# A change to a kernel

A Trainium2 kernel in raw Bass. Each change is traced through the code before it is run; then its result is given, and at the end why.

## The inputs

From the reference program:

~~~python
kernel_name = 'mk_flamingo_gated_d1_seqx_r4_073d47'
~~~

The reference program's inputs, by name, type and shape:

~~~text
x: float32 [32, 128, 256]
ctx_1024: float32 [32, 128, 256]
g_xattn: float32 [1]
g_ffn: float32 [1]
L0_xattn_igate_w: float32 [8, 768]
L0_xattn_igate_b: float32 [8]
L0_xattn_fgate_w: float32 [8, 768]
L0_xattn_fgate_b: float32 [8]
L0_xattn_ln_scale: float32 [256]
L0_ffn_wg: float32 [256, 8]
L0_ffn_w1: float32 [8, 256, 1024]
L0_ffn_b1: float32 [8, 1024]
L0_ffn_w2: float32 [8, 1024, 256]
L0_ffn_b2: float32 [8, 256]
~~~

## The kernel

This version passes the check below. Parts that the changes do not touch are left out, as marked.

~~~python
from contextlib import ExitStack
import concourse.bass as bass
from concourse import mybir
F32 = mybir.dt.float32
F32R = mybir.dt.float32r
BF16 = mybir.dt.bfloat16
I32 = mybir.dt.int32
U32 = mybir.dt.uint32
ALU = mybir.AluOpType
ACT = mybir.ActivationFunctionType
AX_X = mybir.AxisListType.X
P = 128
# ... lines 13 to 17 left out
def flamingo_block(nc, x, ctx_in, g_xattn, g_ffn, igate_w, igate_b, fgate_w, fgate_b, ln_scale,
                   wg, w1, b1, w2, b2, out):
    B, S, D = x.shape
    HEADS = igate_w.shape[0]
    DH = D // HEADS
    DC = D // P
    E, _, HID = w1.shape
    HC = HID // P
    TOP = 2
    N = B * S
    CAP = -(-TOP * N // E)
    assert out.shape[0] == N + CAP
    assert S == P and HEADS * DH == D and CAP % P == 0 and B % 16 == 0
    GB = 4
    GROUPS = B // GB
    GW = GB * S
# ... lines 34 to 37 left out
    VW = DH + 1
    VWIN = 3 * VW
    LPAD = 96
    SLOT_TILES = CAP // P
    W = E * SLOT_TILES
# ... lines 43 to 47 left out
    a_dram = nc.dram_tensor("a_scratch", [B, HEADS, PARTS, S], BF16, kind="Internal").ap()
    m_dram = nc.dram_tensor("m_scratch", [PARTS, B, HEADS, S], BF16, kind="Internal").ap()
    xn_dram = nc.dram_tensor("xn_scratch", [N, D + E], F32, kind="Internal").ap()
    x_rows = x.rearrange("b s d -> (b s) d")
    ctx_rows = ctx_in.rearrange("b s d -> (b s) d")
    with ExitStack() as keep:
        def sb(name, shape, dt=F32, stack=keep):
            return stack.enter_context(nc.sbuf_tensor(name, shape, dt))
        def sem(name):
            return keep.enter_context(nc.semaphore(name))
        ident = sb("ident", [P, P])
# ... lines 59 to 62 left out
        w_raw2 = sb("w_raw2", [P, HC, D])
        b1_rows = sb("b1_rows", [E * HC, P])
        b1_cols = sb("b1_cols", [P, E * HC])
        b2_all = sb("b2_all", [P, E, D])
        gx = sb("gx", [P, 2])
        tanh_g = sb("tanh_g", [P, 2])
        logits = sb("logits", [P, B, E])
# ... lines 70 to 82 left out
        qT = sb("qT", [P, DC, N], stack=att)
        kT = sb("kT", [P, DC, N], stack=att)
        cell = ExitStack()
        q_rows = sb("q_rows", [P, 2, GB, D], stack=cell)
# ... lines 87 to 90 left out
        gate_rows = sb("gate_rows", [2 * HEADS, 3 * D], stack=cell)
# ... lines 92 to 96 left out
        PW = PAIR_TILES * S
        ig_p = sb("ig_p", [P, PAIR_TILES, S], stack=cell)
        fg_p = sb("fg_p", [P, PAIR_TILES, S], stack=cell)
# ... lines 100 to 104 left out
        av = sb("av", [P, PW], stack=cell)
        mv = sb("mv", [P, PW], stack=cell)
        msum = sb("msum", [P, PW], stack=cell)
        nm = sb("nm", [P, PW], stack=cell)
        res1 = sb("res1", [P, 2, PW], stack=cell)
        negm = sb("negm", [P, PW], stack=cell)
        parts = sb("parts", [P, 2, PARTS, PW], BF16, stack=cell)
        ones_row = sb("ones_row", [P, S], stack=cell)
        zero_row = sb("zero_row", [P, S], stack=cell)
        nmT = sb("nmT", [P, B * HEADS], stack=cell)
        mask_bf = sb("mask_bf", [P, 4, S], BF16, stack=cell)
        z_lhs = sb("z_lhs", [P, 4, S], BF16, stack=cell)
        z_rhs = sb("z_rhs", [P, 4, HEADS * S], BF16, stack=cell)
        k_st = sb("k_st", [P, 2, DC, 2, S], stack=cell)
        q_bd = sb("q_bd", [P, 2, DC, 4, 2, S], stack=cell)
        v_ext = sb("v_ext", [P, 2, (HEADS + 2) * VW], stack=cell)
        decay = sb("decay", [P, 2, HEADS * S], stack=cell)
        cT = sb("cT", [P, 2, HEADS * S], stack=cell)
        den = sb("den", [P, 2, HEADS], stack=cell)
        den2 = sb("den2", [P, 2, HEADS], stack=cell)
        rden = sb("rden", [P, 2, HEADS], stack=cell)
        hn = sb("hn", [P, 2, HEADS, DH], stack=cell)
        h_st = sb("h_st", [P, 2, 6], stack=cell)
        h_mv = sb("h_mv", [P, 2, 2], stack=cell)
        h_var = sb("h_var", [P, 1], stack=cell)
        h_rstd = sb("h_rstd", [P, 2, 1], stack=cell)
        h_sc = sb("h_sc", [P, 2, D], stack=cell)
        ls = sb("ls", [P, D], stack=cell)
        ls_t = sb("ls_t", [P, D], stack=cell)
# ... lines 134 to 138 left out
        xnT = sb("xnT", [P, DC, S], stack=cell)
        wg_sb = sb("wg_sb", [P, DC, E], stack=cell)
        wg_pad = sb("wg_pad", [P, DC, LPAD // E, E], stack=cell)
        gates_only = ExitStack()
        x_in = sb("x_in", [P, 2, GB, D], stack=gates_only)
        c_in = sb("c_in", [P, 2, GB, D], stack=gates_only)
        gates_only.close()
        x_c = sb("x_c", [P, 4, D], stack=cell)
        c_c = sb("c_c", [P, 4, D], stack=cell)
        x1 = sb("x1", [P, 4, D], stack=cell)
        xn = sb("xn", [P, 4, D], stack=cell)
# ... lines 150 to 173 left out
        before = rt("before", [P, TOP, E, B])
        after = rt("after", [P, E, B])
# ... lines 176 to 196 left out
        w2h = sb("w2h", [P, 2, HC, D], F32R)
        w2l = sb("w2l", [P, 2, HC, D], F32R)
        xg = sb("xg", [P, 2, UT, D + E])
# ... lines 200 to 207 left out
        y_b = sb("y_b", [P, 2, UT, D])
        y_w = sb("y_w", [P, 2, UT, D])
        ps = keep.enter_context(nc.psum_tensor("ps", [P, 8, 512], F32))
# ... lines 211 to 230 left out
        gate_done = sem("gate_done")
# ... lines 232 to 239 left out
        const_v = sem("const_v")
        pe_ld = [sem("pe_ld0"), sem("pe_ld1")]
# ... lines 242 to 246 left out
        exp_done = sem("exp_done")
# ... lines 248 to 262 left out
        xnT_done = sem("xnT_done")
        lg_ps = sem("lg_ps")
        lg_done = sem("lg_done")
        x1_st = [sem("x1_st0"), sem("x1_st1")]
        xn_st = [sem("xn_st0"), sem("xn_st1")]
        dump_st = sem("dump_st")
# ... lines 269 to 295 left out
        xh_done = sem("xh_done")
        xl_done = sem("xl_done")
        g1_ps = sem("g1_ps")
        gelu_done = sem("gelu_done")
        hh_done = sem("hh_done")
        hl_done = sem("hl_done")
        y_ps = sem("y_ps")
        yb_done = sem("yb_done")
        yw_done = sem("yw_done")
        six_done = sem("six_done")
        y_st = sem("y_st")
        MISC = 6
        A_SPLIT, M_SPLIT = 14, 15
        CONSTS = 10
        NJ = 4
        LOADS = 16 * (NJ + 3)
        LAST_LAG = 5
        def later(step, n):
            return not isinstance(step, int) or step >= n
        def last_use(m):
            return 3 if m >= 3 else m + HC - max(n for n in range(HC) if n % 3 == m)
        def live(step, n):
            return not isinstance(step, int) or 0 <= step < n
        block = keep.enter_context(nc.Block())
        @block.sync
        def _(sp):
            def load_group(g, k):
                if not isinstance(g, int) or g >= 2:
                    sp.wait_ge(kT_ps, 2 * (g - 1))
                    sp.sem_inc(waited, 1)
                sp.dma_start(c_in[:, k], ctx_rows[bass.ds(g * GW, GW)].rearrange("(b p) d -> p b d", p=P)).then_inc(c_ld[k], 16)
                if not isinstance(g, int) or g >= 2:
                    sp.wait_ge(q_done, 4 * (g - 1))
                    sp.sem_inc(waited, 1)
                sp.dma_start(x_in[:, k], x_rows[bass.ds(g * GW, GW)].rearrange("(b p) d -> p b d", p=P)).then_inc(x_ld[k], 16)
# ... lines 331 to 334 left out
            load_group(1, 1)
            sp.dma_start(gate_b[0:HEADS, :], igate_b.rearrange("(h a) -> h a", a=1)).then_inc(misc_ld, 16)
            sp.dma_start(gate_b[HEADS:2 * HEADS, :], fgate_b.rearrange("(h a) -> h a", a=1)).then_inc(misc_ld, 16)
            sp.dma_start(ls[:], ln_scale.rearrange("(a d) -> a d", a=1).broadcast_to([P, D])).then_inc(misc_ld, 16)
            sp.dma_start(gx[:, 0:1], g_xattn.rearrange("(a d) -> a d", a=1).broadcast_to([P, 1])).then_inc(misc_ld, 16)
            sp.dma_start(gx[:, 1:2], g_ffn.rearrange("(a d) -> a d", a=1).broadcast_to([P, 1])).then_inc(misc_ld, 16)
            sp.dma_start(wg_sb[:], wg.rearrange("(c p) e -> p c e", p=P)).then_inc(misc_ld, 16)
            load_group(2, 0)
            load_group(3, 1)
            for g in range(4, GROUPS):
                load_group(g, g % 2)
                if g == 5:
                    sp.wait_ge(const_v, 2)
                    sp.dma_start(out[N:N + CAP].rearrange("(p j) d -> p (j d)", p=P),
                                 q_bd[:, 1].rearrange("p c j b s -> p (c j b s)")).then_inc(dump_st, 16)
            pairs = gates_dram.rearrange("h (b s) -> b h s", s=S)
            def load_gates(t):
                for k in range(2):
                    sp.wait_ge(gate_st[k], 16 * (t + 1) * GROUPS // (2 * PAIR_TILES))
                sp.dma_start(fg_p[:, t], pairs[t * BT:(t + 1) * BT, HEADS:2 * HEADS]).then_inc(pair_ld[t], 16)
                sp.dma_start(ig_p[:, t], pairs[t * BT:(t + 1) * BT, 0:HEADS]).then_inc(pair_ld[t], 16)
            def store_parts(t):
                ts = slice(t * S, (t + 1) * S)
                sp.wait_ge(sc_v[t], A_SPLIT)
                sp.dma_start(a_dram[t * BT:(t + 1) * BT].rearrange("b h j s -> (b h) j s"), parts[:, 0, :, ts]).then_inc(part_st[t], 16)
                sp.wait_ge(sc_v[t], M_SPLIT)
                sp.dma_start(m_dram[:, t * BT:(t + 1) * BT].rearrange("j b h s -> (b h) j s"), parts[:, 1, :, ts]).then_inc(part_st[t], 16)
            def load_qk(i, r):
                pair, t = 2 * i + r, r % 2
                if later(pair, 2):
                    sp.wait_ge(s_ps, 2 * pair - 2)
                two = bass.ds(2 * pair * S, 2 * S)
                sp.dma_start(k_st[:, t], kT[:, :, two].rearrange("p c (b s) -> p c b s", s=S)).then_inc(pe_ld[t], 16)
                for j in range(NJ):
                    sp.dma_start(q_bd[j * DH:(j + 1) * DH, t, :, j],
                                 qT[j * DH:(j + 1) * DH, :, two].rearrange("p c (b s) -> p c b s", s=S)).then_inc(pe_ld[t], 16)
            def load_z(i, r):
                pair, t = 2 * i + r, r % 2
                slots = slice(2 * t, 2 * t + 2)
                sp.dma_start(z_lhs[PARTS:PARTS + KA, slots],
                             a_dram[bass.ds(2 * pair, 2)].rearrange("b h j s -> (h j) b s")).then_inc(pe_ld[t], 16)
                sp.dma_start(z_rhs[0:PARTS, slots],
                             m_dram[:, bass.ds(2 * pair, 2)].rearrange("j b h s -> j b (h s)")).then_inc(pe_ld[t], 16)
            def pair_rows(rows, pair):
                return rows[bass.ds(2 * pair * S, 2 * S)].rearrange("(b p) d -> p b d", p=P)
            def load_c(i, r):
                pair, t = 2 * i + r, r % 2
                if later(pair, 2):
                    sp.wait_ge(v_ready, 2 * pair - 2)
                sp.dma_start(c_c[:, 2 * t:2 * t + 2], pair_rows(ctx_rows, pair)).then_inc(cc_ld[t], 16)
            def load_x(i, r):
                pair, t = 2 * i + r, r % 2
                if later(pair, 2):
                    sp.wait_ge(x1_done, 2 * pair - 2)
                sp.dma_start(x_c[:, 2 * t:2 * t + 2], pair_rows(x_rows, pair)).then_inc(xc_ld[t], 16)
            def store_rows(i, r):
# ... lines 391 to 394 left out
                sp.dma_start(pair_rows(xn_dram, pair)[:, :, 0:D], xn[:, 2 * t:2 * t + 2]).then_inc(xn_st[t], 16)
            load_gates(0)
            sp.wait_ge(dump_st, 16)
# ... lines 398 to 403 left out
            sp.wait_ge(q_done, GB * GROUPS)
            sp.wait_ge(kT_ps, DC * GROUPS)
# ... lines 406 to 411 left out
            sp.wait_ge(qT_done, GROUPS)
            sp.wait_ge(kT_done, DC * GROUPS)
# ... lines 414 to 419 left out
            sp.dma_start(b2_all[:], b2.rearrange("(a e) d -> a e d", a=1).broadcast_to([P, E, D])).then_inc(w_ld, 16)
# ... lines 421 to 432 left out
            sp.dma_start(xn_dram[:, D:D + E].rearrange("(b p) e -> p b e", p=P), gw_all[:]).then_inc(gw_st, 16)
            with sp.Fori(1, E) as e:
# ... lines 435 to 437 left out
                sp.dma_start(w_raw1[:], w1[bass.ds(e, 1)].rearrange("e (c p) h -> p (e c) h", p=P)).then_inc(w_ld, 16)
                sp.wait_ge(w2h_done, e)
                sp.wait_ge(w2l_done, e)
                sp.dma_start(w_raw2[:], w2[bass.ds(e, 1)].rearrange("e (k p) d -> p (e k) d", p=P)).then_inc(w_ld, 16)
            sp.wait_ge(y_st, 16 * E * SLOT_TILES)
        @block.gpsimd
        def _(pool):
            nc.gpsimd.memset(ident[:], 0.0).then_inc(rt_c, 1)
            nc.gpsimd.memset(later_bf[:], 0.0).then_inc(rt_c, 1)
            pool.wait_ge(rt_c, 2)
            nc.gpsimd.affine_select(out=ident[:], in_=ident[:], compare_op=ALU.not_equal, fill=1.0, base=0,
# ... lines 449 to 466 left out
            nc.gpsimd.tensor_copy(ident_bf[:], ident[:]).then_inc(const_ready, 1)
# ... lines 468 to 471 left out
            nc.gpsimd.affine_select(out=mask_bf[:], in_=mask_bf[:], compare_op=ALU.is_ge, fill=MASKED, base=0,
                                    pattern=[[0, 4], [1, S]], channel_multiplier=-1).then_inc(const_ready, 1)
            nc.gpsimd.memset(z_lhs[0:PARTS], 1.0).then_inc(const_ready, 1)
            for g in range(2, 4):
                group_rstd(g, g % 2)
                for j in range(PARTS):
                    if (j < 2) == (g == 2):
                        pool.wait_ge(rt_c, 5 + j)
                        nc.gpsimd.affine_select(out=z_rhs[:, 0].rearrange("p (h s) -> p h s", h=HEADS),
                                                in_=z_rhs[:, 0].rearrange("p (h s) -> p h s", h=HEADS),
                                                compare_op=ALU.not_equal, fill=1.0, base=-(PARTS + j),
                                                pattern=[[-PARTS, HEADS], [0, S]], channel_multiplier=1).then_inc(rt_c, 1)
            with pool.Fori(2, GROUPS // 2) as i:
# ... lines 485 to 490 left out
            for e in range(E):
                nc.gpsimd.memset(rank[:, :, e:e + 1], float(E - e)).then_inc(rt_p, 1)
# ... lines 493 to 499 left out
            def head_rstd(i, r):
                b, k = 4 * i + r, r % 2
                if later(b, 1):
                    pool.wait_ge(h_rs, b)
                if later(b, 2):
# ... lines 505 to 510 left out
            def row_rstd(i, r):
                b, k = 4 * i + r, r % 2
                if later(b, 1):
                    pool.wait_ge(x_rs, b)
                if later(b, 2):
# ... lines 516 to 523 left out
                nc.gpsimd.tensor_scalar(x_bias[:, k], x_mv[:, k, 0:1], x_rstd[:, k], -1.0, ALU.mult, ALU.mult).then_inc(x_rs, 1)
# ... lines 525 to 536 left out
            pool.wait_ge(lg_done, B)
# ... lines 538 to 541 left out
            for q in range(4):
                if q == 2:
                    pool.wait_ge(gw_v, 7)
                    nc.gpsimd.tensor_tensor(gval[:], probs[:], grec[:].unsqueeze(1).broadcast_to([P, TOP, B]), ALU.mult).then_inc(gw_p, 1)
                    pool.wait_ge(gw_p, 1)
                    nc.gpsimd.tensor_scalar(gw_t[:], gval[:], tanh_g[:, 1:2], None, ALU.mult).then_inc(gw_p, 1)
                    pool.wait_ge(gw_p, 2)
                    nc.gpsimd.tensor_tensor(gw_e[:].rearrange("p k b e -> p (k b) e"), chosen[:].rearrange("p k b e -> p (k b) e"),
                                            gw_t[:].rearrange("p k b -> p (k b)").unsqueeze(2).broadcast_to([P, KT, E]),
                                            ALU.mult).then_inc(gw_p, 1)
# ... lines 552 to 554 left out
                ks = slice(q * QK, (q + 1) * QK)
                nc.gpsimd.tensor_tensor(colval[:, ks, 0], colhot[:, ks], tile1[:, ks].unsqueeze(2).broadcast_to([P, QK, W]),
                                        ALU.mult).then_inc(cv_id, 1)
# ... lines 558 to 561 left out
            pool.wait_ge(dump_st, 16)
            def gather(u, k):
# ... lines 564 to 568 left out
                nc.gpsimd.tensor_copy(g_ix[:, k], gather_idx[:, bass.ds(u * UT, UT)]).then_inc(ix_done, 1)
                pool.wait_ge(ix_done, u + 1)
                pool.sem_inc(waited, 1)
                for j in range(UT):
                    nc.gpsimd.indirect_dma_start(xg[:, k, j], None, xn_dram,
                                                 bass.IndirectOffsetOnAxis(ap=g_ix[:, k, j:j + 1], axis=0)).then_inc(xg_ld[k], 16)
            def scatter(u, k):
# ... lines 576 to 578 left out
                nc.gpsimd.tensor_copy(s_ix[:, k], scatter_idx[:, bass.ds(u * UT, UT)]).then_inc(six_done, 1)
                pool.wait_ge(six_done, u + 1)
                for j in range(UT):
                    pool.wait_ge(yw_done, UT * u + j + 1)
                    pool.sem_inc(waited, 1)
                    nc.gpsimd.indirect_dma_start(out, bass.IndirectOffsetOnAxis(ap=s_ix[:, k, j:j + 1], axis=0),
# ... lines 585 to 599 left out
        def _(act):
            def copy_kT(g):
                for c in range(DC):
                    act.wait_ge(kT_ps, DC * g + c + 1)
                    nc.scalar.copy(kT[:, c, bass.ds(g * GW, GW)], ps[:, c, :]).then_inc(kT_done, 1)
            def copy_gates(g, k):
# ... lines 606 to 608 left out
                nc.scalar.activation(gates_sb[:, k], ps[0:2 * HEADS, 4, :], ACT.Identity, bias=gate_b[:, 0:1]).then_inc(gate_done, 1)
                act.wait_ge(gate_done, g + 1)
                act.dma_start(gates_dram[:, bass.ds(g * GW, GW)], gates_sb[:, k]).then_inc(gate_st[k], 16)
            def softplus(t):
                ts = slice(t * S, (t + 1) * S)
                act.wait_ge(sc_v[t], 1)
                nc.scalar.activation(fe[:, ts], fa[:, ts], ACT.Exp).then_inc(sc_a[t], 1)
                act.wait_ge(sc_a[t], 1)
                nc.scalar.activation(fl[:, ts], fe[:, ts], ACT.Ln, bias=1.0).then_inc(sc_a[t], 1)
            def exp_max(t):
                ts = slice(t * S, (t + 1) * S)
                act.wait_ge(sc_v[t], 7)
                nc.scalar.activation(nm[:, ts], msum[:, ts], ACT.Exp, scale=-1.0).then_inc(sc_a[t], 1)
            for g in range(GROUPS):
                copy_kT(g)
                if g == 0:
                    act.wait_ge(wT_done, 1)
                    nc.scalar.copy(gate_wT[:], ps[:, 5, 0:3 * DC * 2 * HEADS].rearrange("p (c g) -> p c g", g=2 * HEADS)).then_inc(wT_copied, 1)
                    nc.scalar.copy(b1_cols[:], ps[:, 6, 0:E * HC]).then_inc(wT_copied, 1)
                    act.wait_ge(misc_ld, 16 * MISC)
                    nc.scalar.activation(tanh_g[:], gx[:], ACT.Tanh).then_inc(tg_done, 1)
                if g == GROUPS - 1:
                    softplus(0)
                if g >= 2:
                    copy_gates(g - 2, g % 2)
                if g == 4:
                    act.wait_ge(rt_c, 8)
                    for k in range(1, 4):
                        nc.scalar.copy(z_rhs[:, k], z_rhs[:, 0]).then_inc(const_ready, 1)
            copy_gates(GROUPS - 2, 0)
            exp_max(0)
            copy_gates(GROUPS - 1, 1)
            def decays(i, r):
                b, k = 4 * i + r, r % 2
                if later(b, 2):
                    act.wait_ge(cT_done, b - 1)
                act.wait_ge(z_ps, b + 1)
                nc.scalar.activation(decay[:, k], ps[:, 0:2, :].rearrange("p a b -> p (a b)"), ACT.Exp).then_inc(exp_done, 1)
            def values(i, r):
                b, k = 4 * i + r, r % 2
                if later(b, 2):
                    act.wait_ge(h_ps, b - 1)
                act.wait_ge(cc_ld[r // 2 % 2], 16 * (i + r // 4) + 16)
                nc.scalar.copy(v_ext[:, k, 0:HEADS * VW].rearrange("p (h e) -> p h e", e=VW)[:, :, 0:DH],
                                      c_c[:, r % 4].rearrange("p (h e) -> p h e", e=DH)).then_inc(v_ready, 1)
            def norm_rows(i, r):
                b, k, t = 4 * i + r, r % 2, r % 4
                if later(b, 4):
                    act.wait_ge(xnT_ps, b - 3)
                    act.wait_ge(xn_st[t // 2], 16 * (i + r // 4))
                act.wait_ge(x_rs, b + 1)
                nc.scalar.activation(xn[:, t], x1[:, t], ACT.Identity, bias=x_bias[:, k, 0:1],
                                     scale=x_rstd[:, k, 0:1]).then_inc(xn_done, 1)
            def copy_xnT(i, r):
                b = 4 * i + r
                if later(b, 1):
                    act.wait_ge(lg_ps, b)
                act.wait_ge(xnT_ps, b + 1)
                nc.scalar.copy(xnT[:], ps[:, 6, 0:DC * S].rearrange("p (c s) -> p c s", s=S)).then_inc(xnT_done, 1)
            def copy_logits(i, r):
                b = 4 * i + r
                act.wait_ge(lg_ps, b + 1)
                nc.scalar.copy(logits[:, bass.ds(b, 1)].rearrange("p a e -> p (a e)"), ps[:, 7, 0:E]).then_inc(lg_done, 1)
            def act_step(i, r):
                for stage, lag in ((copy_xnT, 5), (decays, 0), (copy_logits, 5), (norm_rows, 4), (values, 0)):
                    if live(4 * i + r - lag, B):
                        stage(i, r - lag)
            for r in range(8):
                act_step(0, r)
                if r == 2:
                    softplus(1)
                if r == 3:
                    exp_max(1)
            with act.Fori(2, B // 4) as i:
                for r in range(4):
                    act_step(i, r)
            for r in range(B, B + LAST_LAG):
                act_step(0, r)
            act.wait_ge(top_v, 2)
            nc.scalar.activation(rexp[:], rz[:], ACT.Exp).then_inc(rt_a, 1)
            for q in range(4):
                ks = slice(q * QK, (q + 1) * QK)
                act.wait_ge(pos_v[q // 2], 5 + q // 2)
                nc.scalar.copy(row_rep[:, q], row_i[:, ks].unsqueeze(2).broadcast_to([P, QK, P])).then_inc(row_done, 1)
                act.wait_ge(hot_v, q + 1)
                nc.scalar.mul(colval[:, ks, 1], colhot[:, ks], part_f[:, 0:1]).then_inc(cv_w, 1)
            def split_w(i, r):
                e, k = 2 * i + r // 2, r // 2 % 2
                act.wait_ge(w_ld, 32 * e + 48)
                if later(e, 2):
                    act.wait_ge(g1_ps, 2 * HC * (e - 1))
                nc.scalar.copy(w1h[:, k], w_raw1[:]).then_inc(w1h_done, 1)
                if later(e, 2):
                    act.wait_ge(y_ps, 2 * 2 * (e - 1))
                nc.scalar.copy(w2h[:, k], w_raw2[:]).then_inc(w2h_done, 1)
            def keep_weights(i, r):
                u, k = 4 * i + r, r % 2
                act.wait_ge(xg_ld[k], 16 * UT * (2 * i + r // 2 + 1))
                if later(u, 4):
                    act.wait_ge(yw_done, UT * (u - 3))
                nc.scalar.copy(w_u[:, r % 4].unsqueeze(2), xg[:, k, :, bass.ds(D + 2 * i + r // 2, 1)]).then_inc(wu_done, 1)
            def round_x(i, r):
                u, k = 4 * i + r, r % 2
                for c in range(DC):
                    act.wait_ge(xT_ps, DC * u + c + 1)
                    if later(u, 2):
                        act.wait_ge(g1_ps, HC * (u - 1))
                    nc.scalar.copy(xh[:, k, c], ps[:, c, :]).then_inc(xh_done, 1)
            def gelu(i, r):
                u = 4 * i + r
                for m in range(HC):
                    act.wait_ge(g1_ps, HC * u + m + 1)
                    if later(u, 1) or m >= 3:
                        act.wait_ge(hl_done, HC * u + m + 1 - last_use(m))
                    act.sem_inc(waited, 1)
                    nc.scalar.activation(hf[:, m % 3], ps[:, 2 + m % 3, :], ACT.Gelu,
                                         bias=b1_cols[:, bass.ds(HC * (2 * i + r // 2) + m, 1)]).then_inc(gelu_done, 1)
            def weigh_y(i, r):
                u, k = 4 * i + r, r % 2
                for j in range(UT):
                    if j % 2 == 0:
                        act.wait_ge(yb_done, 2 * u + j // 2 + 1)
                    if later(u, 2):
                        act.wait_ge(y_st, 16 * UT * (u - 1))
                    nc.scalar.mul(y_w[:, k, j], y_b[:, k, j], w_u[:, r % 4, j:j + 1]).then_inc(yw_done, 1)
            def act_unit(i, r):
                for stage, lag in ((gelu, 1), (keep_weights, 0), (round_x, 0), (split_w, 0), (weigh_y, 2)):
                    if live(4 * i + r - lag, UNITS) and (stage is not split_w or later(4 * i + r, 1) and r % 2 == 0):
# ... lines 737 to 749 left out
        def _(pe):
            def keep_clock(n, bank=7):
                for _ in range(n):
                    nc.tensor.matmul(ps[:, bank, 0:P], ident[:], ident[:], start=True, stop=True)
            pe.wait_ge(const_ready, 1)
            keep_clock(6)
            def turn_ctx(g, k):
                pe.wait_ge(c_ld[k], 16 * ((g - k) // 2) + 16 if isinstance(g, int) else 8 * (g - k) + 16)
                for c in range(DC):
                    if not isinstance(g, int) or g >= 1:
                        pe.wait_ge(kT_done, DC * (g - 1) + c + 1)
                    for b in range(GB):
                        last = nc.tensor.transpose(ps[:, c, b * S:(b + 1) * S], c_in[:, k, b, c * P:(c + 1) * P], ident[:])
                    last.then_inc(kT_ps, 1)
            def turn_q(g, k):
# ... lines 765 to 767 left out
                for c in range(DC):
                    for b in range(GB):
                        last = nc.tensor.transpose(ps[:, 2 + c, b * S:(b + 1) * S], q_rows[:, k, b, c * P:(c + 1) * P], ident[:])
                last.then_inc(qT_ps, 1)
            def gates(g):
                pe.wait_ge(qT_done, g + 1)
                pe.wait_ge(kT_done, DC * (g + 1))
                if not isinstance(g, int) or g >= 1:
                    pe.wait_ge(gate_done, g)
                for c in range(DC):
                    nc.tensor.matmul(ps[0:2 * HEADS, 4, :], gate_wT[:, c], qT[:, c, bass.ds(g * GW, GW)], start=(c == 0), stop=False)
                for c in range(DC):
                    last = nc.tensor.matmul(ps[0:2 * HEADS, 4, :], gate_wk[:, c], kT[:, c, bass.ds(g * GW, GW)], start=False, stop=(c == DC - 1))
                last.then_inc(gate_ps, 1)
            for g in range(GROUPS):
# ... lines 783 to 787 left out
                if g == 0:
                    pe.wait_ge(gw_ld, 16 * 3)
                    for c in range(3 * DC):
                        nc.tensor.transpose(ps[:, 5, c * 2 * HEADS:(c + 1) * 2 * HEADS], gate_rows[:, c * P:(c + 1) * P],
                                            ident[0:2 * HEADS, 0:2 * HEADS])
                    nc.tensor.transpose(ps[:, 6, 0:E * HC], b1_rows[:], ident[0:E * HC, 0:E * HC]).then_inc(wT_done, 1)
# ... lines 794 to 800 left out
            gates(GROUPS - 2)
            turn_q(GROUPS - 1, (GROUPS - 1) % 2)
            gates(GROUPS - 1)
            def turn_max(t):
                pe.wait_ge(sc_a[t], 3)
                nc.tensor.transpose(ps[:, 7, t * P:(t + 1) * P], nm[:, t * S:(t + 1) * S], ident[:]).then_inc(nmT_ps, 1)
            def exponents(i, r):
                b, t = 4 * i + r, r % 4
                pe.wait_ge(pe_ld[t // 2], LOADS * (i + r // 4) + LOADS)
                if later(b, 1):
                    pe.wait_ge(exp_done, b)
                for n in range(2):
                    nc.tensor.matmul(ps[:, n, :], z_lhs[:, t], z_rhs[:, t, n * 512:(n + 1) * 512], start=True, stop=False)
                    last = nc.tensor.matmul(ps[:, n, :], ident_bf[:], mask_bf[:].rearrange("p j s -> p (j s)"), start=False, stop=True)
                last.then_inc(z_ps, 1)
            def scores(i, r):
# ... lines 817 to 825 stand in the diff
                pe.wait_ge(cT_done, b + 1)
                pe.wait_ge(v_ready, b + 1)
                if later(b, 1):
                    pe.wait_ge(hn_done, b)
                for h in range(HEADS):
                    last = nc.tensor.matmul(ps[:, 4 + h // 4, (h % 4) * P:(h % 4) * P + VWIN], cT[:, k, h * S:(h + 1) * S],
                                            v_ext[:, k, h * VW:h * VW + VWIN], start=True, stop=True)
                last.then_inc(h_ps, 1)
            def turn_xn(i, r):
                b = 4 * i + r
                if later(b, 1):
                    pe.wait_ge(xnT_done, b)
                pe.wait_ge(xn_done, b + 1)
                for c in range(DC):
                    last = nc.tensor.transpose(ps[:, 6, c * S:(c + 1) * S], xn[:, r % 4, c * P:(c + 1) * P], ident[:])
                last.then_inc(xnT_ps, 1)
            def router(i, r):
                b = 4 * i + r
                if later(b, 1):
                    pe.wait_ge(lg_done, b)
                pe.wait_ge(xnT_done, b + 1)
                for c in range(DC):
                    last = nc.tensor.matmul(ps[:, 7, 0:LPAD], xnT[:, c], wg_pad[:, c].rearrange("p r e -> p (r e)"),
                                            start=(c == 0), stop=(c == DC - 1))
                last.then_inc(lg_ps, 1)
            def pe_step(i, r):
                for stage, lag in ((turn_xn, 5), (exponents, 0), (scores, 0), (router, 5), (head_sums, 1)):
                    if live(4 * i + r - lag, B):
                        stage(i, r - lag)
            pe.wait_ge(const_ready, CONSTS)
            pe.wait_ge(const_v, 4)
            for r in range(8):
                if r == 1:
                    turn_max(0)
                if r == 5:
                    turn_max(1)
                    pe.wait_ge(nmT_done, 2)
                pe_step(0, r)
            with pe.Fori(2, B // 4) as i:
                for r in range(4):
                    pe_step(i, r)
            for r in range(B, B + LAST_LAG):
                pe_step(0, r)
            for k in range(TOP):
# ... lines 870 to 873 left out
            pe.wait_ge(lg_done, B)
            for q in range(4):
# ... lines 876 to 880 left out
                for kt in range(q * QK, (q + 1) * QK):
                    last = nc.tensor.matmul(ps[:, 4, 0:2 * W], rowhot[:, kt], colval[:, kt].rearrange("p a w -> p (a w)"),
                                            start=(kt == 0), stop=(kt == KT - 1))
            last.then_inc(slot_ps, 1)
            def turn_x(i, r):
                u, k = 4 * i + r, r % 2
                pe.wait_ge(xg_ld[k], 16 * UT * (2 * i + r // 2 + 1))
                for c in range(DC):
                    if later(u, 1):
                        pe.wait_ge(xl_done, DC * (u - 1) + c + 1)
                    for j in range(UT):
                        last = nc.tensor.transpose(ps[:, c, j * P:(j + 1) * P], xg[:, k, j, c * P:(c + 1) * P], ident[:])
                    last.then_inc(xT_ps, 1)
            def hidden(i, r):
# ... lines 895 to 897 left out
                for m in range(HC):
                    bank = 2 + m % 3
                    if later(u, 1) or m >= 3:
                        pe.wait_ge(gelu_done, HC * u + m + 1 - last_use(m))
                    ms = slice(m * P, (m + 1) * P)
                    for c in range(DC):
# ... lines 904 to 907 left out
                        last = nc.tensor.matmul(ps[:, bank, :], w1l[:, wk, c, ms], xh[:, k, c], start=False, stop=(c == DC - 1))
                    last.then_inc(g1_ps, 1)
            def outputs(i, r):
# ... lines 911 to 914 left out
                for j in range(UT):
                    if j % 2 == 0 and later(u, 1):
                        pe.wait_ge(yb_done, 2 * (u - 1) + j // 2 + 1)
                    js = slice(j * P, (j + 1) * P)
                    o = ps[:, 5 + j // 2, (j % 2) * D:(j % 2 + 1) * D]
                    for m in range(HC):
                        nc.tensor.matmul(o, hh[:, k, m, js], w2h[:, wk, m], start=(m == 0), stop=False)
                        nc.tensor.matmul(o, hh[:, k, m, js], w2l[:, wk, m], start=False, stop=False)
                        last = nc.tensor.matmul(o, hl[:, k, m, js], w2h[:, wk, m], start=False, stop=(m == HC - 1))
                    if j % 2 == 1:
                        last.then_inc(y_ps, 1)
            def pe_unit(i, r):
                for stage, lag in ((hidden, 1), (turn_x, 0), (outputs, 2)):
                    if live(4 * i + r - lag, UNITS):
                        stage(i, r - lag)
            pe.wait_ge(slots_done, 2)
            keep_clock(14)
            for r in range(4):
                pe_unit(0, r)
            with pe.Fori(1, UNITS // 4) as i:
                for r in range(4):
                    pe_unit(i, r)
            for r in range(UNITS, UNITS + 2):
                pe_unit(0, r)
        @block.vector
        def _(dve):
            nc.vector.memset(q_bd[:, 0], 0.0).then_inc(const_v, 1)
            def stats(g, k):
                dve.wait_ge(x_ld[k], 16 * ((g - k) // 2) + 16 if isinstance(g, int) else 8 * (g - k) + 16)
                if not isinstance(g, int) or g >= 1:
                    dve.wait_ge(stats_done, g)
                if not isinstance(g, int) or g >= 2:
                    dve.wait_ge(q_done, GB * (g - 1))
                    dve.wait_ge(rstd_done, g - 1)
                for b in range(GB):
                    last = nc.vector.bn_stats(g_stats[:, b], x_in[:, k, b])
                last.then_inc(g_seq, 1)
                dve.wait_ge(g_seq, g + 1)
                dve.sem_inc(waited, 1)
                for b in range(GB):
                    last = nc.vector.bn_aggr(g_mv[:, k, b], g_stats[:, b])
                last.then_inc(stats_done, 1)
            def normalise(g, k):
# ... lines 958 to 961 left out
                for b in range(GB):
                    nc.vector.tensor_scalar(q_rows[:, k, b], x_in[:, k, b], g_mv[:, k, b, 0:1], g_rstd[:, k, b:b + 1],
                                            ALU.subtract, ALU.mult).then_inc(q_done, 1)
            def copy_qT(g):
                dve.wait_ge(qT_ps, g + 1)
                nc.vector.tensor_copy(qT[:, :, bass.ds(g * GW, GW)], ps[:, 2:4, :]).then_inc(qT_done, 1)
            def fgate_abs(t):
                dve.wait_ge(pair_ld[t], 16 * 2)
                nc.vector.scalar_tensor_tensor(out=fa[:, t * S:(t + 1) * S], in0=fg_p[:, t], scalar=-1.0, in1=fg_p[:, t], op0=ALU.mult,
                                               op1=ALU.min).then_inc(sc_v[t], 1)
            def scans(t):
                ts = slice(t * S, (t + 1) * S)
# ... lines 974 to 977 left out
                nc.vector.tensor_tensor_scan(cs[:, ts], ones_row[:], logf[:, ts], 0.0, ALU.mult, ALU.add).then_inc(sc_v[t], 1)
# ... lines 979 to 983 left out
                nc.vector.tensor_scalar(negm[:, ts], mv[:, ts], -1.0, None, ALU.mult).then_inc(sc_v[t], 1)
                nc.vector.tensor_tensor(msum[:, ts], cs[:, ts], mv[:, ts], ALU.add).then_inc(sc_v[t], 1)
            def split_scans(t):
                ts = slice(t * S, (t + 1) * S)
# ... lines 988 to 999 left out
            def keep_max(t):
                dve.wait_ge(nmT_ps, t + 1)
                nc.vector.tensor_scalar(nmT[:, t * P:(t + 1) * P], ps[:, 7, t * P:(t + 1) * P], NORM_EPS, None, ALU.add).then_inc(nmT_done, 1)
            stats(0, 0)
            dve.wait_ge(wT_copied, 1)
            nc.vector.tensor_tensor(gate_wk[:], gate_wT[:, DC:2 * DC], gate_wT[:, 2 * DC:3 * DC], ALU.add).then_inc(wk_ready, 1)
            for g in range(1, GROUPS):
                if g >= 2:
                    copy_qT(g - 2)
                normalise(g - 1, (g - 1) % 2)
                if g == GROUPS - 1:
                    fgate_abs(0)
                stats(g, g % 2)
                if g == 3:
                    nc.vector.memset(q_bd[:, 1], 0.0).then_inc(const_v, 1)
                if g == 4:
                    nc.vector.memset(ones_bf[:], 1.0)
                    nc.vector.memset(ones_row[:], 1.0)
                    nc.vector.memset(zero_row[:], 0.0)
                    dve.wait_ge(misc_ld, 16 * MISC)
                    nc.vector.tensor_copy(wg_pad[:], wg_sb[:].unsqueeze(2).broadcast_to([P, DC, LPAD // E, E])).then_inc(const_v, 1)
                    dve.wait_ge(tg_done, 1)
                    nc.vector.tensor_scalar(ls_t[:], ls[:], tanh_g[:, 0:1], None, ALU.mult).then_inc(const_v, 1)
            copy_qT(GROUPS - 2)
            scans(0)
            normalise(GROUPS - 1, (GROUPS - 1) % 2)
            split_scans(0)
            copy_qT(GROUPS - 1)
            def weigh(i, r):
                b, k = 4 * i + r, r % 2
                if later(b, 2):
                    dve.wait_ge(h_ps, b - 1)
                dve.wait_ge(exp_done, b + 1)
                dve.wait_ge(s_ps, b + 1)
                nc.vector.scalar_tensor_tensor(out=cT[:, k], in0=ps[:, 2:4, :].rearrange("p a b -> p (a b)"),
                                               scalar=float(DH) ** -0.5, in1=decay[:, k], op0=ALU.mult,
                                               op1=ALU.mult).then_inc(cT_done, 1)
            hp = ps[:, 4:6, :].rearrange("p a (h w) -> p (a h) w", w=P)
            hrow = hn[:].rearrange("p k h e -> p k (h e)")
            def head_den(i, r):
                b, k = 4 * i + r, r % 2
                if later(b, 2):
                    dve.wait_ge(hsc_done, b - 1)
                dve.wait_ge(h_ps, b + 1)
                nc.vector.scalar_tensor_tensor(out=den[:, k].unsqueeze(2), in0=hp[:, :, DH:DH + 1], scalar=NORM_EPS,
                                               in1=nmT[:, bass.ds(b * HEADS, HEADS)].unsqueeze(2),
                                               op0=ALU.subtract, op1=ALU.max, reverse0=True).then_inc(p1_seq, 1)
            def head_den2(i, r):
                k = r % 2
                dve.wait_ge(p1_seq, 4 * (4 * i + r) + 1)
                nc.vector.scalar_tensor_tensor(out=den2[:, k].unsqueeze(2), in0=hp[:, :, DH:DH + 1], scalar=NORM_EPS,
                                               in1=den[:, k].unsqueeze(2), op0=ALU.add, op1=ALU.max).then_inc(p1_seq, 1)
            def head_rden(i, r):
# ... lines 1053 to 1055 left out
            def head_scale(i, r):
                k = r % 2
                dve.wait_ge(p1_seq, 4 * (4 * i + r) + 3)
                nc.vector.tensor_tensor(hn[:, k], hp[:, :, 0:DH], rden[:, k].unsqueeze(2).broadcast_to([P, HEADS, DH]),
                                        ALU.mult).then_inc(hn_done, 1)
# ... lines 1061 to 1063 left out
            def head_mean(i, r):
                b, k = 4 * i + r, r % 2
                if later(b, 2):
# ... lines 1067 to 1070 left out
            def head_center(i, r):
                b, k = 4 * i + r, r % 2
                if later(b, 2):
                    dve.wait_ge(x1_done, b - 1)
                dve.wait_ge(h_stat, b + 1)
                nc.vector.scalar_tensor_tensor(out=h_sc[:, k], in0=hrow[:, k], scalar=h_mv[:, k, 0:1], in1=ls_t[:],
                                               op0=ALU.subtract, op1=ALU.mult).then_inc(hsc_done, 1)
            def residual(i, r):
# ... lines 1079 to 1081 left out
                if later(b, 4):
# ... lines 1083 to 1085 left out
                nc.vector.scalar_tensor_tensor(out=x1[:, t], in0=h_sc[:, k], scalar=h_rstd[:, k], in1=x_c[:, t],
                                               op0=ALU.mult, op1=ALU.add).then_inc(x1_done, 1)
            def row_stats(i, r):
                b = 4 * i + r
                if later(b, 1):
# ... lines 1091 to 1093 left out
            def row_mean(i, r):
                b, k = 4 * i + r, r % 2
                if later(b, 2):
# ... lines 1097 to 1106 left out
            dve.wait_ge(const_v, 4)
# ... lines 1108 to 1130 left out
            dve.wait_ge(lg_done, B)
            nc.vector.tensor_reduce(rmax[:], logits[:], AX_X, ALU.max).then_inc(top_v, 1)
            dve.wait_ge(top_v, 1)
            nc.vector.tensor_tensor(rz[:], logits[:], over(rmax[:]), ALU.subtract).then_inc(top_v, 1)
            def first_key():
                dve.wait_ge(top_v, 2)
                nc.vector.scalar_tensor_tensor(out=rkey[:, 0], in0=rz[:], scalar=0.0, in1=rank[:], op0=ALU.is_ge,
                                               op1=ALU.mult).then_inc(top_v, 1)
# ... lines 1139 to 1147 left out
            def drop_first():
                dve.wait_ge(rt_a, 1)
                nc.vector.scalar_tensor_tensor(out=score[:], in0=chosen[:, 0], scalar=-2.0, in1=rexp[:],
                                               op0=ALU.mult, op1=ALU.add).then_inc(top_v, 1)
# ... lines 1152 to 1157 left out
            def second_key():
                dve.wait_ge(top_v, 8)
                nc.vector.tensor_tensor(rkey[:, 1], req[:], rank[:], ALU.mult).then_inc(top_v, 1)
            def pos_before(k):
                dve.wait_ge(count_ps, k + 1)
                nc.vector.tensor_tensor_scan(before[:, k].rearrange("p e b -> p (e b)"), reset[:].rearrange("p e b -> p (e b)"),
                                             ps[:, 2 * k, 0:E * B], 0.0, ALU.mult, ALU.add).then_inc(pos_v[k], 1)
# ... lines 1165 to 1178 left out
            def pos_own(k):
                dve.wait_ge(pos_v[k], 2 + k)
                nc.vector.tensor_tensor(locsel[:, k], loc[:, k], onehot[:, k], ALU.mult).then_inc(pos_v[k], 1)
# ... lines 1182 to 1186 left out
            def pos_cut(k):
                kb = slice(k * B, (k + 1) * B)
# ... lines 1189 to 1192 left out
                nc.vector.tensor_scalar(col_b[:, kb], kmax[:, k], -float(SLOT_TILES), float(W), ALU.mult, ALU.add).then_inc(pos_v[k], 1)
            def pos_column(k):
                kb = slice(k * B, (k + 1) * B)
                dve.wait_ge(pos_v[k], 6 + k)
                nc.vector.tensor_tensor(col_s[:, kb], col_i[:, kb], col_b[:, kb], ALU.add).then_inc(pos_v[k], 1)
            def hot_columns(q):
                ks = slice(q * QK, (q + 1) * QK)
# ... lines 1200 to 1214 left out
            def soft_best():
                dve.wait_ge(gw_v, 3)
                nc.vector.tensor_tensor(probs[:], best[:], rrec[:].unsqueeze(1).broadcast_to([P, TOP, B]), ALU.mult).then_inc(gw_v, 1)
# ... lines 1218 to 1267 left out
            nc.vector.scalar_tensor_tensor(out=slot_t[:], in0=slot_n[:, 0], scalar=float(S), in1=slot_n[:, 1], op0=ALU.mult,
# ... lines 1269 to 1271 left out
            nc.vector.tensor_scalar(gather_idx[:], slot_t[:], -float(P), 0.0, ALU.add, ALU.max).then_inc(slots_done, 1)
            dve.wait_ge(rt_v, 3)
            nc.vector.tensor_tensor(dumped[:], empty[:], dump[:], ALU.mult).then_inc(rt_v, 1)
            dve.wait_ge(rt_v, 4)
            nc.vector.scalar_tensor_tensor(out=scatter_idx[:], in0=slot_t[:], scalar=-float(P), in1=dumped[:],
# ... lines 1277 to 1288 left out
            def split_h(i, r):
                u, k = 4 * i + r, r % 2
                if later(u, 2):
# ... lines 1292 to 1297 left out
            def bias_y(i, r):
                u, k = 4 * i + r, r % 2
                for j in range(UT // 2):
                    dve.wait_ge(y_ps, 2 * u + j + 1)
                    if later(u, 2):
                        dve.wait_ge(yw_done, UT * (u - 1))
                    nc.vector.tensor_tensor(y_b[:, k, 2 * j:2 * j + 2], ps[:, 5 + j, :].rearrange("p (a d) -> p a d", d=D),
                                            b2_all[:, bass.ds(2 * i + r // 2, 1)].broadcast_to([P, 2, D]), ALU.add).then_inc(yb_done, 1)
            def dve_unit(i, r):
                for stage, lag in ((split_h, 1), (rest_x, 0), (rest_w, 0), (bias_y, 2)):
                    if live(4 * i + r - lag, UNITS) and (stage is not rest_w or later(4 * i + r, 1) and r % 2 == 0):
# ... lines 1309 to 1340 left out
~~~

## The check

Each version is built for the chip and then run in the instruction-level simulator with its race detector on. The run must end, and the outputs must be finite and agree with the reference within bounds. A version can fail by a data race, a semaphore race, a deadlock, NaN or inf, wrong values, a read of memory that it has not written, or a refusal by the build. The simulator fills memory that was never written with NaN and refuses most reads of bytes that still belong to an earlier tile.

## Change 1, to the kernel above

~~~diff
--- before.py
+++ after.py
@@ -817,9 +817,11 @@
                 b, t = 4 * i + r, r % 4
                 if later(b, 1):
                     pe.wait_ge(cT_done, b)
+                own = bass.ds(b * S, S)
                 for c in range(DC):
-                    last = nc.tensor.matmul(ps[:, 2 + c, :].rearrange("p (j s) -> p j s", s=S), k_st[:, t // 2, c, t % 2],
-                                            q_bd[:, t // 2, c, :, t % 2], start=True, stop=True)
+                    for j in range(NJ):
+                        js = slice(j * DH, (j + 1) * DH)
+                        last = nc.tensor.matmul(ps[:, 2 + c, j * S:(j + 1) * S], kT[js, c, own], qT[js, c, own], start=True, stop=True)
                 last.then_inc(s_ps, 1)
             def head_sums(i, r):
                 b, k = 4 * i + r, r % 2
~~~

### Trace

1. The diff has one hunk, in `scores`.
 - It adds `own = bass.ds(b * S, S)`, a column window of 128 in `kT` and `qT`.
 - It replaces one matmul per `c` (operands `k_st`, `q_bd`) by four per `c`, over `js` = partitions 32j to 32j+31, into `ps[:, 2 + c, j*S:(j+1)*S]`, which is bank 2 or 3.
 - `last.then_inc(s_ps, 1)` stays on the final matmul.

2. Shapes. `z_rhs` has HEADS*S columns, used as two pieces of 512, so HEADS = 8. `NJ = 4` heads per chunk fill 128 partitions, which gives DH = 32, D = 256, DC = 2. Each new matmul has stationary `kT[js, c, own]` [32, 128], moving `qT[js, c, own]` [32, 128] and output [128, 128] fp32. That output is 512 bytes per partition, within one 2 KiB bank. Start partitions are 0, 32, 64, 96. The Trainium skill's TensorE page allows those four row positions, and both operands start at the same one. Operand form is legal.

3. Are the values the same? `load_qk` places head j's rows of `qT` in block j of `q_bd`, over zeros. The old product for block j therefore summed only partitions 32j to 32j+31. The new K=32 product sums exactly those. Column order j*S+s equals the old (j s). The window b*S equals the old pair window 2*pair*S plus (b mod 2)*S: b=0 reads 0:128, b=5 reads 640:768, b=B-1 reads the last 128 columns of N. Each has `start=True, stop=True`, so clearing the bank's written-bits by j=1 does not disturb j=0's finished data. Arithmetic closes.

4. Who writes `qT` and `kT` before PE reads them? `copy_qT` on VectorE increments `qT_done`, and `copy_kT` on ScalarE increments `kT_done`. PE runs `gates(GROUPS - 1)` before `pe_step`. It waits `pe.wait_ge(qT_done, g + 1)` = GROUPS and `pe.wait_ge(kT_done, DC * (g + 1))` = DC*GROUPS. All columns are written under those names. Closed.

5. Could the SP transfers or later tensors disturb these reads? `load_qk` only reads `kT` and `qT`, so nothing there conflicts. It still waits `s_ps`, 2*pair-2, and `s_ps` still rises once per b. `exponents` still waits LOADS on `pe_ld`, so counts balance. Allocation after `att` closes is partly left out; where those tensors land cannot be settled from the printed lines. No fault is claimed there.

6. Banks against other engines. VectorE's `weigh` reads banks 2 and 3 after `s_ps` reaches b+1. PE waits `cT_done` b before the next b: for b=1, one increment from b=0; for b=5, five; for B-1, B-1 increments. The first step follows the qT transposes, read by `copy_qT`; `gates(GROUPS - 1)` waited for that. ScalarE's `decays` uses banks 0 and 1. Closed.

7. TensorE against itself. For c=0 the sequence is:
 - j=0, row tile 0, bank 2 columns 0:128;
 - j=1, row tile 32, bank 2 columns 128:256;
 - j=2, row tile 64, bank 2 columns 256:384;
 - j=3, row tile 96, bank 2 columns 384:512.

 All four write all 128 partitions. Is queue order enough between them? The TensorE page says matmuls in distinct row groups run concurrently, starting about 4 ns apart, though they complete in program order. In-order completion does not stop overlap. The PSUM page says different row tiles cannot access the same PSUM bank at the same time, that software must synchronise them, and that two such writes of one tiling mode into one bank and quadrant raise the collision error. That page measured error 1004 at four or more fp32 columns; here there are 128.

8. Does any line order them? Between j and j+1 there is no wait and no `then_inc`; only `last`, with c=1 and j=3, increments `s_ps`. The suspicion does not close. Between neighbours it arises three times per bank: j=0/1, 1/2, 2/3, again in bank 3, and first at b=0. The c=0,j=3 to c=1,j=0 step changes bank and is clean. The removed form used all 128 rows in one matmul per bank, so no row-tile pair existed there.

9. Neighbours. `exponents` before writes banks 0 and 1; `router` or `head_sums` after writes 7 or 4 and 5. Neither shares bank 2 or 3. The in-order completion makes the single increment on `last` sound for readers.

10. Weighing. Data, counts and operand shapes hold. The fault met first is the unordered set of row-tile writes to bank 2 in the first `scores`, present on every schedule by construction. The remaining uncertainty is whether the race detector models row tiles on one queue. If it did not, the values would agree and the version would pass. The forecast is a PSUM bank conflict reported at the first score matmuls.

Verdict before the run: it fails with a data race (chance of passing: 23 in 100).

### Result

The version was refused by the build.

~~~text
AssertionError: a register-held lhsT / LDWEIGHTS address is not supported with float32 operands
  line 749, in flamingo_block: @block.tensor
  line 868, in _: pe_step(i, r)
  line 856, in pe_step: stage(i, r - lag)
  line 824, in scores: last = nc.tensor.matmul(ps[:, 2 + c, j * S:(j + 1) * S], kT[js, c, own], qT[js, c, own], start=True, stop=True)
~~~

## Why change 1 failed

Another version passed the same check. Against the failing version (the hunks that bear on the fault; 9 others are left out):

~~~diff
--- before.py
+++ after.py
@@ -116,7 +116,8 @@
         z_lhs = sb("z_lhs", [P, 4, S], BF16, stack=cell)
         z_rhs = sb("z_rhs", [P, 4, HEADS * S], BF16, stack=cell)
         k_st = sb("k_st", [P, 2, DC, 2, S], stack=cell)
-        q_bd = sb("q_bd", [P, 2, DC, 4, 2, S], stack=cell)
+        q_st = sb("q_st", [P, 2, DC, 2, S], stack=cell)
+        zero_rows = sb("zero_rows", [P, CAP * D // P], stack=cell)
         v_ext = sb("v_ext", [P, 2, (HEADS + 2) * VW], stack=cell)
         decay = sb("decay", [P, 2, HEADS * S], stack=cell)
         cT = sb("cT", [P, 2, HEADS * S], stack=cell)
@@ -365,9 +368,7 @@
                     sp.wait_ge(s_ps, 2 * pair - 2)
                 two = bass.ds(2 * pair * S, 2 * S)
                 sp.dma_start(k_st[:, t], kT[:, :, two].rearrange("p c (b s) -> p c b s", s=S)).then_inc(pe_ld[t], 16)
-                for j in range(NJ):
-                    sp.dma_start(q_bd[j * DH:(j + 1) * DH, t, :, j],
-                                 qT[j * DH:(j + 1) * DH, :, two].rearrange("p c (b s) -> p c b s", s=S)).then_inc(pe_ld[t], 16)
+                sp.dma_start(q_st[:, t], qT[:, :, two].rearrange("p c (b s) -> p c b s", s=S)).then_inc(pe_ld[t], 16)
             def load_z(i, r):
                 pair, t = 2 * i + r, r % 2
                 slots = slice(2 * t, 2 * t + 2)
@@ -817,11 +819,11 @@
                 b, t = 4 * i + r, r % 4
                 if later(b, 1):
                     pe.wait_ge(cT_done, b)
-                own = bass.ds(b * S, S)
                 for c in range(DC):
                     for j in range(NJ):
                         js = slice(j * DH, (j + 1) * DH)
-                        last = nc.tensor.matmul(ps[:, 2 + c, j * S:(j + 1) * S], kT[js, c, own], qT[js, c, own], start=True, stop=True)
+                        last = nc.tensor.matmul(ps[:, 2 + j, c * S:(c + 1) * S], k_st[js, t // 2, c, t % 2],
+                                                q_st[js, t // 2, c, t % 2], start=True, stop=True)
                 last.then_inc(s_ps, 1)
             def head_sums(i, r):
                 b, k = 4 * i + r, r % 2
~~~

The deciding rule comes from the message: a float32 `lhsT` may not have a register-held address. Change 1 sets `own = bass.ds(b * S, S)` with `b = 4 * i + r`, and passes `kT[js, c, own]` as `lhsT`. `kT` is allocated by `sb` with the default F32.

In the unrolled `for r in range(8)` calls, `i` is 0, so `own` is a constant window such as 640:768 for b=5, and the build gets through them. Inside `with pe.Fori(2, B // 4) as i` the loop index is a register, so the column offset of the stationary operand is one too. The traceback passes through that loop's `pe_step(i, r)`, and the assertion fires at the `scores` matmul. The exact r, c and j are not printed; r=0, c=0, j=0 is likely.

The removed `k_st[:, t // 2, c, t % 2]` used `t = r % 4`, a Python integer, so its address was fixed. The passing version returns to that form with `k_st[js, t // 2, c, t % 2]` and `q_st[js, t // 2, c, t % 2]`. SP's transfers from `kT` and `qT`, whose window `two` is register-held in the loop, fill `k_st` and `q_st`. The register address thus sits on a DMA source and not on a float32 `lhsT`. This cures the cause.

The trace in hindsight. Step 2 went wrong. It ended with "Operand form is legal" after checking shape, output size and start partitions only. It never asked whether the free-dimension offset of the stationary operand was a constant. Step 3 computed windows for b=0, b=5 and b=B-1 as numbers, although from `pe.Fori(2, B // 4)` on, `b` is a register expression. `own = bass.ds(b * S, S)`, the F32 default of `sb` and the removed `k_st` index by `t` showed the change from static to register-held.

Steps 7 and 8 named a second fault: four row tiles writing one bank with nothing between them. The PSUM page supports it, but no run tested it, since no program was built. Step 10 ranked it first although a build check comes before any simulation. The passing version does not have it: `ps[:, 2 + j, c * S:(c + 1) * S]` gives each row tile its own bank.

To carry over. When a change makes a float32 matmul read its stationary operand straight from a large tensor inside a `Fori`, check whether the `lhsT` offset depends on the loop register; an unrolled prologue with an integer index does not show it.
